# A change to a kernel

A Trainium2 kernel in Tile. Each change is traced through the code before it is run; then its result is given, and at the end why.

## The inputs

From the reference program:

~~~python
kernel_name = 'mk_cond_seq_d4_seqx_r2_1ec00c'
~~~

The reference program's inputs, by name, type and shape:

~~~text
x: float32 [8, 512, 512]
condB_dt: float32 [8]
itok_B_34_63: int32 [8]
fside_Bx16xSxS_0: float32 [8, 16, 512, 512]
itok_B_0_7: int32 [8]
condB_safetyscore: float32 [8]
mask_Bx1xSxS_bk0: bool [8, 1, 512, 512]
L0_cond_A_grid: float32 [2, 512, 512]
L0_cond_B_grid: float32 [3, 512, 512]
L1_cond_W_ada: float32 [512, 1024]
L1_cond_b_ada: float32 [1024]
L1_cond_Wq: float32 [512, 512]
L1_cond_bq: float32 [512]
L1_cond_Wk: float32 [512, 512]
L1_cond_bk: float32 [512]
L1_cond_Wv: float32 [512, 512]
L1_cond_bv: float32 [512]
L1_cond_Wo: float32 [512, 512]
L1_cond_bo: float32 [512]
L1_cond_W1: float32 [512, 2048]
L1_cond_b1: float32 [2048]
L1_cond_W2: float32 [2048, 512]
L1_cond_b2: float32 [512]
L1_cond_g2: float32 [512]
L1_cond_beta2: float32 [512]
L2_cond_Wi: float32 [8, 512, 2048]
L2_cond_bi: float32 [8, 2048]
L2_cond_Wo: float32 [8, 2048, 512]
L2_cond_bo: float32 [8, 512]
L2_cond_gamma: float32 [8, 512]
L2_cond_beta: float32 [8, 512]
L3_cond_U: float32 [512, 32]
L3_cond_V: float32 [512, 32]
L3_cond_safety_bias: float32 [512]
L3_cond_gate_w1: float32 [128, 512]
L3_cond_gate_b1: float32 [128]
L3_cond_gate_w2: float32 [1, 128]
L3_cond_gate_b2: float32 [1]
L3_cond_resp_w: float32 [512, 32]
L3_cond_resp_b: float32 [512]
~~~

## The kernel

This version passes the check below. Parts that the changes do not touch are left out, as marked.

~~~python
import math
from contextlib import ExitStack
import numpy as np
import concourse.bass as bass
import concourse.tile as tile
from concourse import mybir
from concourse.masks import make_identity
from concourse._compat import with_exitstack
F32 = mybir.dt.float32
BF16 = mybir.dt.bfloat16
I32 = mybir.dt.int32
U8 = mybir.dt.uint8
# ... lines 13 to 16 left out
NB = 8
S = 512
D = 512
P = 128
# ... lines 21 to 37 left out
    xp = ctx.enter_context(tc.tile_pool(name="xp", bufs=1))
# ... lines 39 to 49 left out
        return xp.tile([P, R, D], F32, name=f"x{b}", tag=f"x{b % 4}", bufs=1)
# ... lines 51 to 73 left out
        xp.tile([P, KC, D], F32, name=f"wada{h}", tag=f"x{2 + h}", bufs=1) for h in range(2)
# ... lines 75 to 197 left out
):
# ... lines 199 to 206 left out
    with ExitStack() as ctx:
        cp = ctx.enter_context(tc.tile_pool(name="coef", bufs=1))
        gp = ctx.enter_context(tc.tile_pool(name="edge", bufs=1))
# ... lines 210 to 222 left out
        N = n * len(blocks)
# ... lines 224 to 230 left out
        with tc.tile_pool(name="raw", bufs=1) as rp:
# ... lines 232 to 336 left out
        ):
            coefs[m] = dram.tile([S + 2 * o, D], F32, name=f"coef_{m}")
            pin(
                nc.gpsimd.dma_start(
                    coefs[m][o : o + S, :].rearrange("(p r) j -> p r j", r=R), w
# ... lines 342 to 345 left out
            if m in "qg":
                pin(nc.gpsimd.dma_start(coefs[m][S + 1 : S + 2, :], w[P - 1 : P, R - 1, :]))
# ... lines 348 to 397 left out
        pp = gp.tile([N, 3, W], F32, name="pp")
        tt(pp, ec[:, 0:3, C], fe[:, 0:3, C], ALU.mult)
        stt(pp, te, -0.5, pp, ALU.mult, ALU.add)
# ... lines 401 to 403 left out
        stt(se, pp[:, 0, :], 3.0, pp[:, 2, :], ALU.mult, ALU.add)
        stt(se, pp[:, 1, :], -4.0, se, ALU.mult, ALU.add)
# ... lines 406 to 473 left out
):
    nc = tc.nc
    with ExitStack() as ctx:
        wp = ctx.enter_context(tc.tile_pool(name="aw", bufs=1, reuse_waits="tile"))
        pp = ctx.enter_context(tc.tile_pool(name="ap", bufs=2, reuse_waits="tile"))
        ps = ctx.enter_context(tc.tile_pool(name="a_ps", bufs=1, space=PSUM, reuse_waits="tile"))
# ... lines 480 to 492 left out
        def mask_in(b, r):
            mu = pp.tile([P, S], U8, name=f"mu_{b}_{r}", tag="mu", bufs=2)
            pin(nc.sync.dma_start(mu, a["mask"][b, 0].rearrange("(p r) k -> r p k", r=R)[r]))
            mask[b, r] = mu
        def mask_out(b, r):
            m = pp.tile([P, S], BF16, name=f"mk_{b}_{r}", tag=f"mk{r}", bufs=1)
            pin(nc.scalar.activation(m, mask[b, r], AF.Copy, scale=NEG))
            mask[b, r] = m
        def x1_in(b, c):
# ... lines 502 to 505 left out
            if c % 2 == 0:
                x1t[b] = io.tile([P, 2, S], F32, name=f"x1_{b}_{c}", tag="x1", bufs=2)
# ... lines 508 to 532 left out
        def q_block(b, c, tag="m"):
            pr = ps.tile([P, S], F32, name=f"pq_{b}_{c}", tag=tag)
# ... lines 535 to 539 left out
            t = pp.tile([P, S], F32, name=f"qt_{b}_{c}", tag="qt")
# ... lines 541 to 547 left out
        def k_block(b, c, tag="m"):
            pr = ps.tile([P, S], F32, name=f"pk_{b}_{c}", tag=tag)
# ... lines 550 to 554 left out
            t = pp.tile([P, S], F32, name=f"kt_{b}_{c}", tag="kt")
# ... lines 556 to 584 left out
        def coef(n, key, p):
            if key == "e":
                t = xt[n][:, 2 * p : 2 * p + 2, :]
            else:
                tag, bufs = ("gq", 2) if key == "q" else ("gc", 3)
                t = pp.tile([P, 2, D], F32, name=f"g{key}_{n}_{p}", tag=tag, bufs=bufs)
            rows, o = grid["coefs"][key], 2 * p
            if key == "g":
                rows = rows[2 : S + 2, :]
            elif key == "q" and p == 2:
                rows, o = rows[2 : S + 2, :], 2
            else:
                rows = rows[0:S, :]
            pin(nc.sync.dma_start(t, rows.rearrange("(p r) j -> p r j", r=R)[:, o : o + 2, :]))
            gs[n, key, p] = t
        def grid_f(n):
            f = pp.tile([P, R + 2, D], F32, name=f"gf_{n}", tag="gf", bufs=1)
# ... lines 602 to 763 left out
        def head_turn(c):
            if c % 2 == 0:
                head["hT"] = io.tile([P, 2, S], F32, name=f"hT0_{c}", tag="x1", bufs=2)
# ... lines 767 to 769 left out
                tp(tr[:, r, :], h0[r][:, c * P : (c + 1) * P])
            pin(
                nc.vector.tensor_scalar(
                    hT0[c], tr.rearrange("f r p -> f (r p)"), g2[:, 0, c : c + 1],
                    g2[:, 1, c : c + 1], ALU.mult, ALU.add,
                )
            )
        def grid_early(j):
            grid_sums(1, j)
            grid_loads(1, j)
        def halves(b):
            for g in (
                q_block(b, 1), k_block(b, 1), o_block(b - 1, 0), q_block(b, 2), k_block(b, 2),
                o_block(b - 1, 1), q_block(b, 3), k_block(b, 3), o_block(b - 1, 2),
                o_block(b - 1, 3),
            ):
                next(g)
                yield
                for _ in g:
                    pass
                yield
        def fill(b, t):
            n = b + 1
            jobs = []
            if b and t == 0:
                jobs.append(v_block(b, 3))
            if b == 0:
                if t == 0:
                    homes = (("m", 1), ("tr", 2), ("tr", 2), ("ctx", 1))
                    for m in range(4):
                        jobs.append(v_block(0, m, *homes[m]))
                        if m == 0:
                            jobs.append(grid_early(2) for _ in range(1))
                        jobs.append(grid_early(j) for j in (m + 3,))
                    jobs.append(grid_early(7) for _ in range(1))
                    jobs.append(mask_out(0, r) for r in (2, 3))
                elif t == 1:
                    jobs.append(add_bv() for _ in range(1))
                elif t in (2, 3, 4, 7):
                    jobs.append(x1_back(0, (2, 3, 4, 7).index(t)) for _ in range(1))
            if n == NB:
                if t == 0:
                    head["fill"] = halves(b)
                jobs.append(
                    next(head["fill"], None)
                    for _ in range((0, 2, 2, 1, 2, 1, 2, 1, 2, 1, 2, 2, 2, 0, 0, 0)[t])
                )
            elif t in (at_q := (1 if b else 0, 5, 8)):
                jobs.append(q_block(b, at_q.index(t) + 1))
            elif t in (at_k := (2 if b else 1, 6, 9)):
                jobs.append(k_block(b, at_k.index(t) + 1))
            elif t in (3, 4, 7, 10):
                if b:
                    jobs.append(o_block(b - 1, (3, 4, 7, 10).index(t)))
            elif t == 11:
                jobs.append(q_block(n, 0))
            elif t == 13:
                jobs.append(k_block(n, 0))
            elif t >= 12:
                jobs.append(v_block(n, (12, 14, 15).index(t)))
            if n < NB:
                if t in (9, 10):
                    jobs.append(x1_in(n, c) for c in (2 * t - 18, 2 * t - 17))
                if t in (12, 13, 14, 15):
                    jobs.append(x1_back(n, t - 12) for _ in range(1))
                if t >= 12:
                    jobs.append(mask_out(n, t - 12) for _ in range(1))
                if 11 <= t < 15:
                    jobs.append(mask_in(n, t - 11) for _ in range(1))
            elif t == 8:
                jobs.append(head_stats() for _ in range(1))
            elif t in (10, 11):
                jobs.append(head_norm(r) for r in (2 * t - 20, 2 * t - 19))
            elif t in (13, 14, 15):
                jobs.append(head_turn(t - 13) for _ in range(1))
            for j in jobs:
                yield from j
        bias, ss, sums = {}, {}, {}
        pts, ctxs = {}, {}
        pin(nc.gpsimd.tensor_scalar_mul(bqk[:, 0, :], bqk[:, 0, :], QSCALE))
# ... lines 850 to 856 stand in the diff
                        a["bias"][b, 2 * hp : 2 * hp + 2].rearrange("h (p r) k -> r p h k", r=R)[r],
                    )
                )
                bias[b, c, r, u] = bt
        def add_mask(b, c, r):
            for u in range(2):
                bt = bias[b, c, r, u]
                pin(
                    nc.gpsimd.tensor_tensor(
                        bt, bt, mask[b, r][:, None, :].to_broadcast([P, 2, S]), ALU.add
                    )
                )
        def scores(b, c, r):
            for i in range(4):
                s = ps.tile([P, S], F32, name=f"s_{b}_{c}_{r}_{i}", tag=f"s{i}")
                o = i * HD
                mm(
                    s, qs[b, c][o : o + HD, r * P : (r + 1) * P], ks[b, c][o : o + HD, :],
                    True, True,
                )
                ss[i] = s
            if r == 0:
                sums[b, c] = pp.tile([P, 4, R], F32, name=f"sums_{b}_{c}", tag="sums", bufs=3)
        def softmax(b, c, r, u):
            bt = bias[b, c, r, u]
            for i in range(2):
                h = 2 * u + i
                mn = small.tile([P, 1], F32, name=f"mn_{b}_{c}_{r}_{h}", tag=f"mn{h}")
                pin(
                    nc.vector.tensor_tensor_reduce(
                        bt[:, i, :], ss[h], bt[:, i, :], -1.0, 3.0e38, ALU.add, ALU.min, mn
                    )
                )
                pin(
                    nc.scalar.activation(
                        bt[:, i, :], bt[:, i, :], AF.Exp, bias=mn, scale=-1.0,
                        accum_out=sums[b, c][:, h, r : r + 1],
                    )
                )
        def turned(b, c, r, u):
            bt = bias.pop((b, c, r, u))
            for i in range(2):
                h = 2 * u + i
                if r % 2 == 0:
                    pts[b, c, r // 2, h] = pp.tile(
                        [P, KC, 2, P], F32, name=f"pt_{b}_{c}_{r}_{h}", tag=f"pt{h}", bufs=1
                    )
                pt = pts[b, c, r // 2, h]
                tr = ps.tile([P, KC, P], F32, name=f"tr_{b}_{c}_{r}_{h}", tag="tr", bufs=2)
                for k in range(KC):
                    tp(tr[:, k, :], bt[:, i, k * P : (k + 1) * P])
                t = 4 * c + r
                if b == NB - 1:
                    early = ()
                else:
                    early = range(16)
                if i == 0 and not (u == 0 and t in early) and not (b == 0 and t in (*range(1, 8), 11)):
                    pin(nc.vector.tensor_copy(pt[:, :, r % 2, :], tr))
                else:
                    pin(nc.scalar.copy(pt[:, :, r % 2, :], tr))
        def values(b, c, g):
            if g == 0:
                ctxs[b, c] = ps.tile([P, R, P], F32, name=f"ctx_{b}_{c}", tag="ctx")
            cx = ctxs[b, c]
            p4 = [pts.pop((b, c, g, i)) for i in range(4)]
            for k in range(KC):
                for i in range(4):
                    h = 4 * c + i
                    mm(
                        cx[i * HD : (i + 1) * HD, 2 * g : 2 * g + 2, :],
                        vs[b, k][:, h * HD : (h + 1) * HD], p4[i][:, k, :, :],
                        k == 0, k == KC - 1,
                    )
        rd = [dram.tile([P, RK], F32, name=f"rd_{i}") for i in range(2)]
        def inverse(b, c):
            rs = pp.tile([P, 2, NH], F32, name=f"rs_{b}_{c}", tag="rs", bufs=2)
            sm = sums.pop((b, c)).rearrange("p h r -> p (h r)")
            pin(nc.vector.reciprocal(rs, sm[:, None, :].to_broadcast([P, 2, NH])))
            rt = pp.tile([P, 2 * NH], F32, name=f"rt_{b}_{c}", tag="rt", bufs=2)
            pin(nc.vector.transpose(rt, rs.rearrange("p u x -> p (u x)")))
            d = rd[c % 2]
            pin(nc.sync.dma_start(d, rt))
            rbs = sums["b", b, c] = pp.tile([P, S], F32, name=f"rbs_{b}_{c}", tag="rbs", bufs=1)
            rows = d.rearrange("(a u h r) j -> u h a (r j)", u=2, h=4, r=R)[0]
            for h in range(4):
                pin(
                    nc.sync.dma_start(
                        rbs[h * HD : (h + 1) * HD, :].rearrange("d (a x) -> d a x", x=P),
                        rows[h : h + 1].to_broadcast([HD, P // RK, P]),
                    )
# ... lines 947 to 953 stand in the diff
                    ct.rearrange("f (r a j) -> f r a j", r=R, j=RK),
                    ctxs.pop((b, c)).rearrange("f r (a j) -> f r a j", j=RK),
                    rbs.rearrange("f (a r j) -> f r a j", r=R, j=RK), ALU.mult,
                )
            )
            cts[b, c] = ct
        def drain(jobs):
            for _ in jobs:
                pass
        held = []
        units = [(b, c, r) for b in range(NB) for c in range(KC) for r in range(R)]
        n = len(units)
        mask_in(0, 0)
        grid_loads(1, -2)
        load_bias(*units[0])
        grid_loads(1, -1)
        load_w("Wv")
        mask_in(0, 1)
        load_bias(*units[1])
        load_w("Wo")
        for c in range(KC):
            x1_in(0, c)
        grid_early(0)
        mask_out(0, 0)
        pin(nc.scalar.copy(bvr, bvc[:, :, None].to_broadcast([P, KC, P])))
        add_mask(*units[0])
        drain(q_block(0, 0))
        grid_early(1)
        drain(k_block(0, 0, "ctx"))
        mask_out(0, 1)
        load_bias(*units[2])
        mask_in(0, 2)
        mask_in(0, 3)
        load_late()
        scores(*units[0])
        for i in range(n + 2):
            now = units[i] if i < n else None
            old = units[i - 1] if 1 <= i <= n else None
            two = units[i - 2] if i >= 2 else None
            if now:
                jobs = fill(now[0], 4 * now[1] + now[2])
            else:
                jobs = (head_turn(KC - 1) for _ in range(i == n))
            grid_gate(i)
            if i + 1 < n:
                add_mask(*units[i + 1])
            grid_step(i - 1, grid_pow)
            pair = two and two[2] % 2 == 1
            if pair:
                values(two[0], two[1], two[2] // 2)
            for u in range(2):
                final = i == n - 1
                ahead = now and now[0] == NB - 1 and (u or final)
                if ahead and final and u == 0:
                    softmax(*now, 0)
                    softmax(*now, 1)
                elif ahead and not final:
                    softmax(*now, u)
                    while held and now[2] == 2:
                        divide(*held.pop())
                if old:
                    turned(*old, u)
                if now and not ahead:
                    softmax(*now, u)
                while u == 0 and later:
                    later.pop(0)()
                next(jobs, None)
            if old and old[2] == R - 1:
                inverse(*old[:2])
            drain(jobs)
            split = pair and two[2] == R - 1
            if split:
                grid_step(i, lambda n, j: grid_sums(n, j, late=False))
                if now and now[0] == NB - 1 and now[1]:
# ... lines 1028 to 1035 stand in the diff
                head_load(4 * now[1] + now[2])
            grid_step(i, lambda n, j: grid_sums(n, j, early=not split))
            grid_step(i, grid_loads)
            if i + 1 < n:
                scores(*units[i + 1])
        last = [o_block(NB - 1, r, ("m", "s0", "s1", "s2")[r], KC - 1) for r in range(R)]
        for _ in range(3):
            for g in last:
                next(g, None)
        nc.sync.dma_start(x1d[NB - 1], xt[NB - 1])
        head_load(16)
        return wi0, head["x"], hT0
def mlp_stage(tc, a, small, xp, io, wo8, x1d, ident, eidx, sigs, layernorm, rstd_of, phalf, wl3, g2, b1, first):
    nc = tc.nc
    H = 256
    NG = 4
    pin = tc.keep_in_program_order
    with ExitStack() as ctx:
        wp = ctx.enter_context(tc.tile_pool(name="fw", bufs=1, reuse_waits="tile"))
        ap = ctx.enter_context(tc.tile_pool(name="fa", bufs=2, reuse_waits="tile"))
        ps = ctx.enter_context(tc.tile_pool(name="f_ps", bufs=2, space=PSUM, reuse_waits="tile"))
        dp = ctx.enter_context(tc.tile_pool(name="x2_dram", bufs=1, space=bass.MemoryType.DRAM))
        x2d = [dp.tile([P, R, D], F32, name=f"x2d_{b}") for b in range(NB)]
        def mm(out, lhsT, rhs, start, stop):
            pin(nc.tensor.matmul(out, lhsT=lhsT, rhs=rhs, start=start, stop=stop))
        def tp(out, src, idn=ident):
            pin(nc.tensor.transpose(out, src, idn))
        def add(out, x, y, op=ALU.add):
            pin(nc.vector.tensor_tensor(out, x, y, op))
        def gadd(out, x, y, op=ALU.add):
            pin(nc.gpsimd.tensor_tensor(out, x, y, op))
        def quad(t, i, j):
            return t[:, 2 * i : 2 * i + 2, H * j : H * j + H]
        n = 2 * RK
        sb = ap.tile([P, D], F32, name="sb", tag="gamma")
        qm = ap.tile([n, D], F32, name="qm", tag="gamma")
        below = wp.tile([n, RK], F32, name="below")
        qbs = {}
        def square(src, other, tag):
            junk = ap.tile([n, D], F32, name=f"junk_{tag}", tag="tmp", bufs=4)
            s = small.tile([n, 1], F32, name=f"{tag}_s", tag=f"{tag}_s")
            pin(nc.vector.tensor_tensor_reduce(junk, src, other, 1.0, 0.0, ALU.mult, ALU.add, s))
            return s
        def inverse_norm(n2):
            d = small.tile([n, 1], F32, name="gs_d", tag="gs_d")
            pin(nc.gpsimd.tensor_tensor(d, n2, phalf[:n], ALU.pow))
            pin(nc.vector.tensor_scalar(d, d, GS_EPS, None, ALU.add))
            r = small.tile([n, 1], F32, name="gs_r", tag="gs_r")
            pin(nc.vector.reciprocal(r, d))
            return r
        def gs_a(i):
            qb = ap.tile([n, D], F32, name=f"qb_{i}", tag="beta", bufs=2)
            for o in (0, RK):
                pin(
                    nc.gpsimd.dma_start(
                        qb[o : o + RK, :], qm[o + i : o + i + 1, None, :].to_broadcast([1, RK, D])
                    )
                )
            qbs[i] = qb
        def gs_b(i):
            qb = qbs.pop(i)
            n2 = square(qb, qb, "gn")
            dot = square(qm, qb, "gd")
            r = inverse_norm(n2)
            al = small.tile([n, 1], F32, name=f"al_{i}", tag="gs_al")
            pin(nc.vector.tensor_scalar(al, dot, r, r, ALU.mult, ALU.mult))
            pin(nc.vector.tensor_tensor(al, al, below[:, i : i + 1], ALU.mult))
            pin(nc.vector.scalar_tensor_tensor(qm, qb, al, qm, ALU.mult, ALU.add))
            if i + 1 < RK:
                gs_a(i + 1)
        lr = {}
        def low_rank(part):
            if part == 0:
                r = inverse_norm(square(qm, qm, "gn"))
                pin(nc.vector.tensor_scalar(qm, qm, r, None, ALU.mult))
            elif part == 1:
                tr = ps.tile([P, KC, n], F32, name="qtr", tag="tr")
                for c in range(KC):
                    tp(tr[:, c, :], qm[:, c * P : (c + 1) * P], ident[:n, :n])
                lr["qd"] = ap.tile([P, KC, n], F32, name="qd", tag="beta", bufs=2)
# ... lines 1116 to 1252 left out
        def spread(q):
# ... lines 1254 to 1257 left out
            for h in range(2):
                t.append(io.tile([P, 4, 2, R * RK], F32, name=f"bt_{q}_{h}", tag="x1", bufs=2))
# ... lines 1260 to 1271 left out
        bt = {}
        def turn(q):
            bt[q] = spread(q)
            bts[q] = {c: by_rows(bt[q], c) for c in range(KC)}
        def scale(q, c):
            v = chunk(bt[q], c)
# ... lines 1278 to 1525 left out
        def gate(q):
# ... lines 1527 to 1531 left out
            pin(nc.vector.tensor_scalar(h1, pg, 1.0 / S, gb1, ALU.mult, ALU.add))
# ... lines 1533 to 1567 left out
        def last_row(m, y):
# ... lines 1569 to 1622 left out
            pin(nc.scalar.activation(h1, pg, AF.Relu, bias=gb1, scale=1.0 / S))
# ... lines 1624 to 1735 left out
def lay_out(i):
# ... lines 1737 to 1742 left out
    arrays = {
# ... lines 1744 to 1752 left out
        "edge_f": np.concatenate([x[:, :4], x[:, : S - 5 : -1]]),
# ... lines 1754 to 1781 left out
def kernel(**inputs):
# ... lines 1783 to 1790 left out
    aps["out"] = nc.dram_tensor("out_0", (NB, S, D), F32, kind="ExternalOutput").ap()
# ... lines 1792 to 1795 left out
~~~

## The check

Each version is built for the chip and then run in the instruction-level simulator with its race detector on. The run must end, and the outputs must be finite and agree with the reference within bounds. A version can fail by a data race, a semaphore race, a deadlock, NaN or inf, wrong values, a read of memory that it has not written, or a refusal by the build. The simulator fills memory that was never written with NaN and refuses most reads of bytes that still belong to an earlier tile. Tile gives a tile its slot at its first write; tiles of one tag take their slots in the order in which the code first writes them, while other ready work may be reordered; a deadlock over slots is found when the kernel is built.

## Change 1, to the kernel above

~~~diff
--- before.py
+++ after.py
@@ -850,7 +850,8 @@
         def load_bias(b, c, r):
             for u in range(2):
                 hp = 2 * c + u
-                bt = pp.tile([P, 2, S], F32, name=f"bt_{b}_{r}_{hp}", tag="bt", bufs=8)
+                tag, bufs = ("gq", 2) if (b, c, r) == units[-1] else ("bt", 8)
+                bt = pp.tile([P, 2, S], F32, name=f"bt_{b}_{r}_{hp}", tag=tag, bufs=bufs)
                 pin(
                     nc.sync.dma_start(
                         bt,
@@ -947,7 +948,7 @@
                 )
         def divide(b, c):
             rbs = sums.pop(("b", b, c))
-            tag, bufs = (("gq", 2), ("gc", 3))[c // 2] if b == NB - 1 else ("ct", 6)
+            tag, bufs = ("gc", 3) if b == NB - 1 and c < 3 else ("ct", 6)
             ct = pp.tile([P, S], F32, name=f"ct_{b}_{c}", tag=tag, bufs=bufs)
             pin(
                 nc.vector.tensor_tensor(
@@ -1028,8 +1029,10 @@
                     held.append(two[:2])
                 else:
                     divide(two[0], two[1])
-            if i + 3 < n:
+            if i + 3 < n - 1:
                 load_bias(*units[i + 3])
+            if i + 3 == n - 2:
+                load_bias(*units[-1])
             if now and now[0] and now[1:] == ((2, 3) if now[0] < NB - 1 else (3, 3)):
                 nc.sync.dma_start(x1d[now[0] - 1], xt[now[0] - 1])
             if now and now[0] == NB - 1:
~~~

### Trace

1. Hunks in order.
 - `load_bias`: the two tiles of `units[-1]` move from tag `bt` (8) to tag `gq` (2) in pool `pp`; shape `[P, 2, S]` F32 is unchanged.
 - `divide`: for block 7, c = 0, 1, 2 take `gc` (3) and c = 3 takes `ct` (6); before, c = 0, 1 took `gq` and c = 2, 3 took `gc`.
 - Main loop: the regular bias load stops one unit earlier, and the last unit's load is issued by `if i + 3 == n - 2`.

2. Names. Does `units` exist when `load_bias` first compares against it? `units = [...]` comes before `load_bias(*units[0])`, and the closure is read at call time. `units[-1]` is (7, 3, 3), compared as a tuple with `(b, c, r)`. The tile is still stored by `bias[b, c, r, u] = bt`, so readers are unaffected.

3. Loop indices, n = 8·4·4 = 128.
 - i = 0 loads unit 3; units 0 to 2 are loaded before the loop.
 - i = 60 loads unit 63.
 - i = 123: `126 < 127` loads unit 126, then `126 == 126` loads unit 127.
 - i = 124: `127 < 127` is false and `127 == 126` is false.
 Every unit is loaded once. Unit 127 is first read by `add_mask(*units[i + 1])` at i = 126, three trips after its load. Missing and doubled loads are ruled out.

4. Slots of `bt`. Eight slots hold four units. At i = 123 the load of unit 126 replaces unit 122, whose last reads are in `turned(*old, u)` of that same trip, earlier in the code. Unit 127 would have needed unit 123's slots, which are read by `turned` only at i = 124. Does loading it at i = 123 stall? It no longer asks for `bt`, so this question does not apply.

5. Slots of `gq`. Each coefficient tile is `[P, 2, D]` and each bias tile `[P, 2, S]`: 2·512·4 = 4096 bytes per partition in both cases. Two tiles need two slots. In block 7 the old code put the c = 0 and c = 1 contexts there and held them for the final `o_block` reads; both have left. The printed earlier users are the `key == "q"` loads, whose tiles must already have released their slots for the old divides to proceed. At i = 123, unit (7, 2, 3), the new writes come later than the old c = 0 and c = 1 divides. A DMA into SBUF from the sync queue is the same kind of write that `coef` made there. No wait on a later event appears.

6. Slots of `gc`. The old code held two contexts there at the end; the new code holds three, from c = 0 onward. `[P, S]` F32 is 2048 bytes and fits a 4096-byte slot. Would a later `gc` writer wait on a context that is read only at the end? The printed `gc` writer is `coef` for the keys other than `e` and `q`. `grid_early` serves grid 1 around block 0, so grid 7 would fall around block 6, and no block 8 exists. The bodies of `grid_loads`, `grid_step`, `head_load` and `head_norm` are left out, so a hidden `gc` user in block 7 cannot be excluded; no printed line has one.

7. Slots of `ct`. Each earlier block writes four: block 6 takes indices 24 to 27. The new c = 3 tile is index 28, and in rotation it follows index 22, block 5's c = 2, read by `o_block(5, r)` inside block 6. The block 6 tiles are read by `o_block(6, r)` through `halves(7)`. Its ten generators yield twice each, 20 steps; the schedule tuple sums 2+2+1+2+1+2+1+2+1+2+2+2 = 20 by t = 12. The c = 3 divide is at i = 129, after that, so a slot is available on the printed lines.

8. Order of the divides. For c = 0 to 2, `held.append(two[:2])` or `divide` runs as before; only the tag differs. VectorE writes an SBUF tile from a PSUM context and an SBUF `rbs`, so there is one PSUM input, within the limit the Trainium skill's PSUM page gives. `cts[b, c]` keeps its keys for the tail `o_block`.

9. Space. No tag's count or largest tile grows, so the pool does not grow.

10. Weighing. The riskiest new access is the third `gc` context, held to the tail; the printed `gc` writer serves grids that precede block 7, which closes it as far as the text goes. The `gq` bias write is closed by the removal of the c = 0 and c = 1 contexts from that tag. What remains is a possible slot deadlock through an unseen user of `gc` or `ct`. The forecast is a pass.

Verdict before the run: it passes the check (chance of passing: 77 in 100).

### Result

The version passed the check. It also gave the right result on a Trainium2 chip.

## Why change 1 passed

A near version deadlocked:

~~~text
DeadlockException: Deadlock detected!
Tile w1_3_10992 (needed by I-10993, InstDMACopy from kernel.py::192) is waiting for a slot of tag 'x3' of pool 'xp' (bufs=1); all of that tag's slots are held by x7_7726.
Tile wi_1_0_11123 (needed by I-11124, InstDMACopy from kernel.py::192) is waiting for a slot of tag 'x0' of pool 'xp' (bufs=1); all of that tag's slots are held by w1_0_10061.
Tile wi_1_1_11199 (needed by I-11200, InstDMACopy from kernel.py::192) is waiting for a slot of tag 'x1' of pool 'xp' (bufs=1); all of that tag's slots are held by w1_1_10204.
[cut]
~~~

From that version to this one:

~~~diff
--- before.py
+++ after.py
@@ -949,5 +949,5 @@
         def divide(b, c):
             rbs = sums.pop(("b", b, c))
-            tag, bufs = (("gq", 2), ("gc", 3))[c // 2] if b == NB - 1 else ("ct", 6)
+            tag, bufs = ("gc", 3) if b == NB - 1 and c < 3 else ("ct", 6)
             ct = pp.tile([P, S], F32, name=f"ct_{b}_{c}", tag=tag, bufs=bufs)
             pin(
~~~

The weakest place is the `gq` tag, which has two slots. `load_bias` sends the two `[P, 2, S]` tiles of `units[-1]` there, and the main loop loads them at i = 123. In the near version `divide` still put the block 7 contexts c = 0 and c = 1 in `gq`, at i = 118 and i = 122, so both slots were taken first.

The printed calls to `o_block` for block 7 stand only in `last = [...]`, after the loop. In the code they come after the transposes of unit 127, and TensorE work pinned to program order, as `mm` and `tp` of `mlp_stage` are, cannot run before those; the transposes need the softmax of unit 127, which needs its bias tile. The bodies of `o_block` and of this stage's `mm` and `tp` are left out. The bias load would therefore wait on slots freed only by work that depends on it.

The line `tag, bufs = ("gc", 3) if b == NB - 1 and c < 3 else ("ct", 6)` keeps every context out of `gq`. It gives `gc` three tiles for three slots, and c = 3 goes to `ct`.

That line is the only difference between the two runs. The cut message lists waits on `x0`, `x1` and `x3` of pool `xp`, one slot held by `x7_7726`. These are likely knock-on waits; no printed line of it names `gq`. The rule comes from the check's text: a tile takes its slot at its first write, and slot deadlocks are found at build.

The trace in hindsight. The forecast was right. Step 5 decided it: the contexts that were held "for the final `o_block` reads" have left `gq`, so the bias tiles find slots. The recounts hold: unit 127 is loaded once, at i = 123; `ct` index 28 follows index 22; the `halves` schedule sums to 20; the c = 3 divide falls at i = 129. The pass settles the doubt of steps 6 and 10 about an unseen user of `gc` or `ct`: none blocks the build. Steps 5, 6 and 7 leaned on the left-out body of `o_block`, and step 6 also on those of `grid_loads` and `head_load`. The trace did not spell out the cycle that leaving the contexts in `gq` would have closed.

To carry over. When a load moves to another pool tag, list the tiles already holding that tag's slots and check that enough slots for the load are free or are released by work that does not need the load. Then count the slots again for any tile moved away to make room.
